# A change to a kernel

A Trainium2 kernel in raw Bass. Each change is traced through the code before it is run; then its result is given, and at the end why.

## The inputs

From the reference program:

~~~python
kernel_name = 'mk_pixart_seq_d4_seqx_r8_9d4382'
~~~

The reference program's inputs, by name, type and shape:

~~~text
x: float32 [16, 56, 128]
cond_1024: float32 [16, 128]
ctx_1024: float32 [16, 1500, 128]
L0_xcond_ln_gamma: float32 [128]
L0_xcond_ln_beta: float32 [128]
L0_xcond_Wq: float32 [128, 128]
L0_xcond_Wk: float32 [128, 128]
L0_xcond_Wv: float32 [128, 128]
L0_xcond_router_W: float32 [384, 3]
L0_xcond_router_b: float32 [3]
L0_xcond_e_w1: float32 [3, 384, 256]
L0_xcond_e_b1: float32 [3, 256]
L0_xcond_e_w2: float32 [3, 256, 128]
L0_xcond_e_b2: float32 [3, 128]
L0_xcond_gate_w1: float32 [384, 128]
L0_xcond_gate_b1: float32 [128]
L0_xcond_gate_w2: float32 [128, 128]
L0_xcond_gate_b2: float32 [128]
L0_xcond_out_w: float32 [128, 128]
L0_xcond_out_b: float32 [128]
L1_xcond_Wq: float32 [128, 128]
L1_xcond_bq: float32 [128]
L1_xcond_Wkv: float32 [128, 256]
L1_xcond_bkv: float32 [256]
L1_xcond_Wp: float32 [128, 128]
L1_xcond_bp: float32 [128]
L1_xcond_Wss_q: float32 [128, 256]
L1_xcond_bss_q: float32 [256]
L1_xcond_Wss_kv: float32 [128, 256]
L1_xcond_bss_kv: float32 [256]
L2_xcond_W_mod: float32 [128, 768]
L2_xcond_b_mod: float32 [768]
L2_xcond_W_qkv: float32 [128, 384]
L2_xcond_b_qkv: float32 [384]
L2_xcond_W_proj: float32 [128, 128]
L2_xcond_b_proj: float32 [128]
L2_xcond_W_qc: float32 [128, 128]
L2_xcond_b_qc: float32 [128]
L2_xcond_W_kvc: float32 [128, 256]
L2_xcond_b_kvc: float32 [256]
L2_xcond_W_cproj: float32 [128, 128]
L2_xcond_b_cproj: float32 [128]
L2_xcond_W_mlp1: float32 [128, 512]
L2_xcond_b_mlp1: float32 [512]
L2_xcond_W_mlp2: float32 [512, 128]
L2_xcond_b_mlp2: float32 [128]
L3_xcond_ln1_g: float32 [128]
L3_xcond_ln1_b: float32 [128]
L3_xcond_aff1_w: float32 [128, 256]
L3_xcond_aff1_b: float32 [256]
L3_xcond_ln2_g: float32 [128]
L3_xcond_ln2_b: float32 [128]
L3_xcond_aff2_w: float32 [128, 256]
L3_xcond_aff2_b: float32 [256]
L3_xcond_sa_qw: float32 [128, 128]
L3_xcond_sa_qb: float32 [128]
L3_xcond_sa_kw: float32 [128, 128]
L3_xcond_sa_kb: float32 [128]
L3_xcond_sa_vw: float32 [128, 128]
L3_xcond_sa_vb: float32 [128]
L3_xcond_sa_ow: float32 [128, 128]
L3_xcond_sa_ob: float32 [128]
L3_xcond_ca_qw: float32 [128, 128]
L3_xcond_ca_qb: float32 [128]
L3_xcond_ca_kw: float32 [128, 128]
L3_xcond_ca_kb: float32 [128]
L3_xcond_ca_vw: float32 [128, 128]
L3_xcond_ca_vb: float32 [128]
L3_xcond_ca_ow: float32 [128, 128]
L3_xcond_ca_ob: float32 [128]
L3_xcond_ffn_w1: float32 [128, 512]
L3_xcond_ffn_b1: float32 [512]
L3_xcond_ffn_w2: float32 [512, 128]
L3_xcond_ffn_b2: float32 [128]
~~~

## The kernel

This version passes the check below. Parts that the changes do not touch are left out, as marked.

~~~python
from collections import namedtuple
from contextlib import ExitStack
import concourse.bass as bass
from concourse import mybir
F32 = mybir.dt.float32
F16 = mybir.dt.float16
ALU = mybir.AluOpType
ACT = mybir.ActivationFunctionType
AX = mybir.AxisListType
B, T, D = 16, 56, 128
S = 1500
C = 12
KC = S // C
NT = 3
TC = C // NT
TK = S // NT
# ... lines 17 to 20 left out
PW = 2 * T
NP = NH // 2
R = B * T
HR = R // 2
RT = R // PW
E = 3
DFF = 4 * D
# ... lines 28 to 31 left out
UNITS = NP * NT
# ... lines 33 to 36 left out
MISC = [("T", 0), ("T", 1), ("T", 2), ("K", 0), ("K", 1), ("K", 2), ("V", 0), ("V", 1), ("V", 2)]
# ... lines 38 to 41 left out
HB = B // 2
# ... lines 43 to 53 left out
WEIGHTS = [
    "L0_xcond_Wq", "L0_xcond_Wk", "L0_xcond_Wv", "L0_xcond_gate_w1", "L0_xcond_gate_w2", "L0_xcond_out_w",
    "L0_xcond_router_W",
# ... lines 57 to 64 left out
VECTORS = [
    "L0_xcond_ln_gamma", "L0_xcond_ln_beta", "L0_xcond_gate_b1", "L0_xcond_gate_b2", "L0_xcond_out_b",
    "L0_xcond_e_b1", "L0_xcond_e_b2",
# ... lines 68 to 82 left out
HIDDEN = [("hid", j) for j in range(DFF // D)]
# ... lines 84 to 92 left out
MODULATION = {1: (Q_SCALE, Q_SHIFT), 2: (SCALE_A, SHIFT_A), 3: None, 4: (SCALE_M, SHIFT_M), 5: (GAMMA_1, BETA_1),
# ... lines 94 to 97 left out
def chain_steps():
# ... lines 99 to 102 left out
    for stage, layer, u in CHAIN_ORDER:
        chain, was = [], None
        for kind, arg in CHAINS[stage, layer]:
# ... lines 106 to 113 left out
            chain.append(Step(stage, layer, u, kind, arg, counted("step_ready"), done, fed))
# ... lines 115 to 119 left out
def cross_plan(layer):
    plan = {}
    for chain, first in ((STEPS["entry" if layer == 1 else "self", layer, 1], 1), (STEPS["cross", layer, 0], HB + 1)):
        for n, step in enumerate(chain):
            plan[first + n // 2, CHAIN_SLOTS[n % 2]] = step
    return plan
def self_plan(layer):
    plan = {}
    for chain, first in ((STEPS["cross", layer - 1, 1], 0), (STEPS["self", layer, 0], HB + 1)):
        for n, step in enumerate(chain):
            plan[first + n // 2, 2 * (n % 2)] = step
    free = []
    for b in range(B - 2):
        due = -(-len(AHEAD) * (b + 1) // (B - 2))
        free += [(b, place) for place in (1, 0, 2) if (b, place) not in plan][:due - len(free)]
    plan.update(zip(sorted(free), AHEAD))
    order = sorted(plan)
    return {at: (plan[at], plan[order[n - 1]] if n else None) for n, at in enumerate(order)}
# ... lines 138 to 140 left out
def build(nc, x, cond, ctx, w, out, layers=4):
    with ExitStack() as stack:
        sems = {}
        def sem(name):
            if name not in sems:
                sems[name] = stack.enter_context(nc.semaphore(name))
            return sems[name]
        def sb(name, shape, dt=F32):
            return stack.enter_context(nc.sbuf_tensor(name, shape, dt))
        PS = stack.enter_context(nc.psum_tensor("PS", [128, 8, 512], F32))
        W = {}
# ... lines 152 to 154 left out
        for name in FIRST_WEIGHTS:
            W[name] = first_w[:, at:at + w[name].shape[1]].unsqueeze(1)
            at += w[name].shape[1]
        for name in WEIGHTS:
            if name not in FIRST_WEIGHTS:
                rows, cols = w[name].shape
                W[name] = sb(name, [128, rows // 128, cols])
        w1 = sb("w1", [128, E, 3, 2 * D])
        w2 = sb("w2", [128, E, 2, D])
        place, nv = {}, 0
        for name in VECTORS:
            place[name] = nv
# ... lines 167 to 172 left out
        vec = sb("vec", [128, nv])
        router_b = sb("router_b", [128, E])
        std8 = sb("std8", [PW, 2, RT // 2])
        rstd8 = sb("rstd8", [PW, 2, RT // 2])
        def col(name, k=0):
            return vec[:, place[name] + k:place[name] + k + 1]
        half = sb("half", [128, 8])
        ident = sb("ident", [128, 128])
        ident16 = sb("ident16", [128, 128], F16)
        mean_w = sb("mean_w", [128, 128])
        mask16 = sb("mask16", [128, NH])
        mask = sb("mask", [128, 2])
        head_mask = sb("head_mask", [128, 2])
        head_one = sb("head_one", [128, 2])
        to_dims = sb("to_dims", [128, 2, D])
        to_sums = sb("to_sums", [128, 2, D])
        parity = sb("parity", [PW, 2])
# ... lines 190 to 195 stand in the diff
        siluT = sb("siluT", [128, B])
        mod = sb("mod", [128, NM, B])
        X = sb("X", [128, R])
        A_first = sb("A_first", [128, 4, R])
        A = [A_first[:, k, :] for k in range(4)] + [sb(f"A{i}", [128, R]) for i in range(4, 10)]
        CEN, SQ, XH = A[0], A[1], A[3]
        OALL = sb("OALL", [128, R])
        cx = sb("cx", [KC, 2, C, D])
        cxT = sb("cxT", [128, S])
        v_sb = sb("v_sb", [KC, 2, C, NP, VW])
        cx0 = [cx[:, 0, :, :], cx[:, 1, :, :]]
        cx0 += [v_sb[:, p, :, :, :].rearrange("p c r w -> p (c r w)")[:, 0:C * D].rearrange("p (c d) -> p c d", c=C)
                for p in range(2)]
        xrows = cxT[0:PW, 0:RT * D].rearrange("p (k d) -> p k d", k=RT)
# ... lines 210 to 227 left out
        mx = sb("mx", [PW, NP, NT])
# ... lines 229 to 234 left out
        q_split = sb("q_split", [128, 2, HB * PW], F16)
        qh, ql = [q_split[:, k, :].rearrange("p (b h t) -> p b h t", b=HB, h=2) for k in range(2)]
# ... lines 237 to 239 left out
        ev_rows = sb("ev_rows", [T, D])
# ... lines 241 to 246 left out
        v2_b = A[0][0:PW, 0:4 * D].rearrange("p (a s d) -> p a s d", a=2, s=2)
# ... lines 248 to 250 left out
        hidden = w1[:, :, :, :].rearrange("p e k n -> p (e k n)")[:, 0:4 * HR]
        hid_h = [hidden[:, k * HR:(k + 1) * HR] for k in range(4)]
        out_rows = [t[0:PW, 0:RT // 2 * D].rearrange("p (k d) -> p k d", d=D) for t in A[7:9]]
        s_mx = sb("s_mx", [T, NH])
        def ge(eng, name, value=1):
            if not (isinstance(value, int) and value <= 0):
                eng.wait_ge(sem(name), value)
# ... lines 258 to 291 left out
        def pair(k):
            return PS[:, 2 * k:2 * k + 2, 0:HR]
        def halves(t):
            return t.rearrange("p (u r) -> p u r", u=2) if isinstance(t, bass.AP) else t[:, :].rearrange("p (u r) -> p u r", u=2)
        def hcols(t, u):
            return t[:, u * HR:(u + 1) * HR]
        def hbatch(t):
            return t.rearrange("p (b t) -> p b t", b=HB)
        def hspread(k, u):
            return mod[:, k, HB * u:HB * u + HB].unsqueeze(2).to_broadcast([128, HB, T])
        def by_batch(t):
            return t[:, :].rearrange("p (b t) -> p b t", b=B)
        def spread(k):
            return mod[:, k, :].unsqueeze(2).to_broadcast([128, B, T])
        block = stack.enter_context(nc.Block())
        def cross_of(layer):
            if layer == 1:
                return dict(n=0, norm=0, mod=True, kw=W["L1_xcond_Wkv"][:, 0, 0:D], vw=W["L1_xcond_Wkv"][:, 0, D:2 * D],
                            kb=col("L1_xcond_bkv", 0), vb=col("L1_xcond_bkv", 1),
                            ow=W["L1_xcond_Wp"][:, 0, :], ob=col("L1_xcond_bp"))
            if layer == 2:
                return dict(n=1, norm=1, mod=False, kw=W["L2_xcond_W_kvc"][:, 0, 0:D],
                            vw=W["L2_xcond_W_kvc"][:, 0, D:2 * D],
                            kb=col("L2_xcond_b_kvc", 0), vb=col("L2_xcond_b_kvc", 1),
                            ow=W["L2_xcond_W_cproj"][:, 0, :], ob=col("L2_xcond_b_cproj"))
            return dict(n=2, norm=None, mod=False, kw=W["L3_xcond_ca_kw"][:, 0, :], vw=W["L3_xcond_ca_vw"][:, 0, :],
                        kb=col("L3_xcond_ca_kb"), vb=col("L3_xcond_ca_vb"),
                        ow=W["L3_xcond_ca_ow"][:, 0, :], ob=col("L3_xcond_ca_ob"))
        CROSS_Q = {
            1: (W["L1_xcond_Wq"][:, 0, :], col("L1_xcond_bq")),
            2: (W["L2_xcond_W_qc"][:, 0, :], col("L2_xcond_b_qc")),
            3: (W["L3_xcond_ca_qw"][:, 0, :], col("L3_xcond_ca_qb")),
# ... lines 324 to 326 left out
        SELF = {
            2: (0, [W["L2_xcond_W_qkv"][:, 0, k * D:(k + 1) * D] for k in range(3)],
                [col("L2_xcond_b_qkv", k) for k in range(3)],
                W["L2_xcond_W_proj"][:, 0, :], col("L2_xcond_b_proj")),
            3: (1, [W[f"L3_xcond_sa_{k}w"][:, 0, :] for k in "qkv"],
                [col(f"L3_xcond_sa_{k}b") for k in "qkv"],
                W["L3_xcond_sa_ow"][:, 0, :], col("L3_xcond_sa_ob")),
        }
        FFN = {
# ... lines 336 to 339 left out
        LNS = [("x_in", 0), ("x0", 0), ("x1", 1), ("x2_self", 1), ("x2_cross", 1), ("x2", 0), ("x3_cross", 0)]
        def vector_loads(eng, names, signal):
            for name in names:
# ... lines 343 to 345 left out
                n, k = place[name], v.shape[0] // 128
                eng.dma_start(vrows[n:n + k, :], v.rearrange("(k p) -> k p", p=128)).then_inc(sem(signal), 16)
        @block.sync
        def _(sp):
# ... lines 350 to 353 left out
            sp.dma_start(router_b[:, :], w["L0_xcond_router_b"].rearrange("(o e) -> o e", o=1).to_broadcast([128, E]))\
# ... lines 355 to 359 left out
            for layer in range(layers):
                n0 = B * (layer - 1)
                def fetch(dst, b, signal):
                    rows = ctx[bass.ds(b, 1)].rearrange("o (p c) d -> (o p) c d", p=KC)
                    for lo, hi in CX_ROWS:
                        sp.dma_start(dst[lo:hi], rows[lo:hi]).then_inc(sem(signal), 16)
# ... lines 366 to 377 left out
                if layer == 0:
# ... lines 379 to 390 left out
                    for a in range(2):
                        for r in range(64 * a, 64 * a + 2):
                            sp.dma_start(k_st[r:r + 1, :, :, :].rearrange("o p k s -> o (p k) s"),
                                         ones_row.unsqueeze(1).to_broadcast([1, 2 * QUAD, S])).then_inc(sem("k_ones"), 16)
# ... lines 395 to 398 left out
                def k_out(batch, t):
# ... lines 400 to 402 left out
                    for j, part in enumerate(PARTS):
                        src = (k_hi, k_lo)[part]
# ... lines 405 to 415 left out
                def q_out(u):
                    ge(sp, "q_split", 2 * (layer - 1) + u + 1)
                    for j, part in enumerate(Q_PART_OF):
                        src = (qh, ql)[part]
                        sp.dma_start(q_dram[:, :, j, HB * u:HB * u + HB, :], src.rearrange("p b h t -> p b (h t)"))\
                          .then_inc(sem("q_out"), 16)
                def q_stack(u, rows=(0, 1)):
                    lo, hi = HB * u, HB * u + HB
# ... lines 424 to 490 left out
        def _(pool):
            pool.memset(ident[:, :], 0.0).then_inc(sem("ident_zero"), 1)
            pool.memset(mean_w[:, :], 1.0 / D).then_inc(sem("consts"), 1)
# ... lines 494 to 518 left out
            def self_copies(layer):
# ... lines 520 to 530 left out
                for b in range(B):
                    ge(pool, *STEPS["cross", layer - 1, b // HB][-1].done)
                    copies((b, b // 2, b % 2))
                    if HB <= b < HB + NT:
                        split_keys(layer, (0, 0, 0), b - HB)
                    if b >= B - NT:
                        split_keys(layer, (1, 0, 1), b - (B - NT))
            def split_keys(layer, batch, t):
# ... lines 539 to 541 left out
                ge_known(pool, ("k_full_done", NT * n + t + 1), (f"k_out{t}", WRITTEN * n))
                pool.tensor_copy(k_hi[:, cols], k_full[:, p, cols]).then_inc(sem("k_hi_done"), 1)
                ge_known(pool, ("k_hi_done", NT * n + t + 1))
                pool.tensor_tensor(k_lo[:, cols], k_full[:, p, cols], k_hi[:, cols], ALU.subtract)\
                    .then_inc(sem("k_lo_done"), 1)
            def split_first(layer):
                for b in range(2):
                    for t in range(NT):
                        split_keys(layer, (b, 0, b), t)
            def cross_copies(layer, rest):
                cr = cross_of(layer)
                n0 = B * cr["n"]
                def copies(batch):
# ... lines 555 to 562 left out
                    if cr["mod"]:
                        ge(pool, "cxT_done", NT * (b - 1))
                        pool.tensor_copy(mod_b[:, p, :], mod[:, KV_SCALE:KV_SHIFT + 1, bass.ds(b, 1)]
                                         .rearrange("p k o -> p (k o)")).then_inc(sem("mod_copied"), 1)
                def normalise(batch):
# ... lines 568 to 570 left out
                    for c in range(C):
                        last = pool.tensor_scalar(cx[:, p, c, :], cx[:, p, c, :], norm_b[:, p, 0, c:c + 1],
                                                  norm_b[:, p, 1, c:c + 1], ALU.subtract, ALU.mult)
# ... lines 574 to 583 left out
                def attend(batch, following, behind, third):
# ... lines 585 to 587 left out
                    if behind:
                        for t in range(NT):
# ... lines 590 to 612 left out
        def _(act):
            for name in FIRST_WEIGHTS:
                act.dma_start(W[name][:, :, :], w[name].rearrange("(k p) n -> p k n", p=128))\
                   .then_inc(sem("w_first"), 16)
            def norm_steps(k):
                for u in range(2):
                    act.wait_ge(sem("ln_centred"), 2 * k + u + 1)
                    act.activation(halves(SQ)[:, u, :], halves(CEN)[:, u, :], ACT.Square).then_inc(sem("ln_squared"), 1)
                for u in range(2):
                    act.wait_ge(sem("ln_var"), 2 * k + u + 1)
                    act.activation(std8[:, u, :], PS[0:PW, 4 + u, 0:RT // 2], ACT.Sqrt,
                                   bias=eps[0:PW, LNS[k][1]:LNS[k][1] + 1]).then_inc(sem("ln_std"), 1)
            norm_steps(0)
            act.wait_ge(sem("turned"), 1)
            for u in range(2):
                act.wait_ge(sem("ln_done"), u + 1)
                act.activation(halves(A[4])[:, u, :], halves(XH)[:, u, :], ACT.Identity, scale=col("L0_xcond_ln_gamma"),
                               bias=col("L0_xcond_ln_beta")).then_inc(sem("nx_done"), 1)
            act.wait_ge(sem("turned"), 2)
            act.activation(silu_t[:, :], condT[:, :], ACT.Tanh, scale=0.5).then_inc(sem("cond_tanh"), 1)
            def copy_ctx(batch, t):
                b, i, p, r = batch
                act.wait_ge(sem("cxT0_ready"), NT * b + t + 1)
                if t == 0:
                    ge(act, "s0_ready", b)
                act.activation(cxT[:, TK * t:TK * t + TK], PS[:, 6, 0:TK], ACT.Copy).then_inc(sem("cxT0_done"), 1)
# ... lines 639 to 645 left out
            def l0_exp(batch):
                b, i, p, r = batch
                act.wait_ge(sem("neg0_done"), b + 1)
                act.activation(p0[:, p, :].rearrange("q (t k) -> q t k", t=NT), PS[0:T, 3 * p:3 * p + 3, 0:TK], ACT.Exp,
                               bias=neg0[:, p:p + 1], accum_out=sum0[:, p:p + 1]).then_inc(sem("p0_done"), 1)
# ... lines 651 to 654 left out
            def l0_first(n):
                for t in range(NT):
# ... lines 657 to 671 left out
            def preparation(layer):
                cr = cross_of(layer)
                n0 = B * cr["n"]
                def misc(batch, k, bank=MISC_BANK):
# ... lines 676 to 678 left out
                    if kind == "T":
                        act.wait_ge(sem("cxT_ready"), NT * n + t + 1)
                        dst = cxT[:, TK * t:TK * t + TK]
                        if cr["mod"]:
                            if t == 0:
                                act.wait_ge(sem("mod_copied"), b + 1)
                            act.activation(dst, PS[:, bank, 0:TK], ACT.Identity, scale=mod_b[:, p, 0:1],
                                           bias=mod_b[:, p, 1:2]).then_inc(sem("cxT_done"), 1)
                        else:
                            act.activation(dst, PS[:, bank, 0:TK], ACT.Copy).then_inc(sem("cxT_done"), 1)
                    elif kind == "K":
                        act.wait_ge(sem("k_ready"), NT * n + t + 1)
                        ge(act, "k_lo_done", NT * (n - 2) + t + 1)
                        act.activation(k_full[:, p, TK * t:TK * t + TK], PS[:, bank, 0:TK], ACT.Identity, bias=cr["kb"])\
                           .then_inc(sem("k_full_done"), 1)
                    else:
                        act.wait_ge(sem("v_ready"), NT * n + t + 1)
                        act.activation(v_sb[:, p, TC * t:TC * t + TC, :, 0:2 * DH],
                                       PS[0:KC, bank, :].rearrange("p (c r d) -> p c r d", c=TC, r=NP), ACT.Copy)\
                           .then_inc(sem("v_done"), 1)
                return misc
            act.wait_ge(sem("stats_done"), B)
            for k in range(2):
                if k == 1:
                    act.wait_ge(sem("rstd_done"), 1)
                act.activation(std_all[:, :, :], var_all[:, :, :], ACT.Sqrt, bias=eps[0:KC, k:k + 1])\
                   .then_inc(sem("std_done"), 1)
            for e in range(E):
                act.wait_ge(sem("router_shifted"), e + 1)
# ... lines 708 to 722 stand in the diff
            act.activation(halves(A[7]), pair(0), ACT.Tanh, bias=half[:, 7:8], scale=0.25).then_inc(sem("gate_tanh"), 1)
            def evacuate(step, bank):
                if step.kind == "var":
                    act.wait_ge(sem(step.ready[0]), step.ready[1])
                    act.activation(std8[:, step.u, :], PS[0:PW, bank, 0:RT // 2], ACT.Sqrt,
                                   bias=eps[0:PW, LNS[step.arg][1]:LNS[step.arg][1] + 1]).then_inc(sem("step_done_act"), 1)
                elif step.kind == "hid":
                    act.wait_ge(sem(step.ready[0]), step.ready[1])
                    act.activation(hid_h[step.arg], PS[:, bank, 0:HR], ACT.Identity, bias=col(FFN[step.layer][1], step.arg))\
                       .then_inc(sem("step_done_act"), 1)
            def work_on(step):
                if step.kind == "mean":
                    act.wait_ge(sem(step.done[0]), step.done[1])
                    act.activation(sq_h, cen_h, ACT.Square).then_inc(sem("step_fed_act"), 1)
# ... lines 737 to 739 left out
            def q_high(layer, u, h):
# ... lines 741 to 744 left out
                act.activation(qh[:, :, h, :], hbatch(cq_h), ACT.Copy, scale=mask[:, h:h + 1]).then_inc(sem("q_high"), 1)
# ... lines 746 to 779 left out
            def self_attention(layer):
# ... lines 781 to 793 left out
                def beside(b, place):
                    if (b[0], place) in SELF_PLAN[layer]:
                        item, _ = SELF_PLAN[layer][b[0], place]
# ... lines 797 to 828 left out
        def _(pe):
            mm = pe.matmul
            def linear(dst, weights, rows, signal):
                for u in range(2):
                    for k, (wt, r) in enumerate(zip(weights, rows)):
                        last = mm(dst[:, u, :], wt, r(u), start=(k == 0), stop=(k == len(rows) - 1))
                last.then_inc(sem(signal), 1)
            def half_of(t):
                return lambda u: halves(t)[:, u, :]
# ... lines 838 to 842 left out
            def norm_steps(k):
# ... lines 844 to 846 left out
                for u in range(2):
                    mm(pair(0)[:, u, :], mean_w[:, :], halves(X)[:, u, :], start=True, stop=True).then_inc(sem("ln_mean"), 1)
                for u in range(2):
                    pe.wait_ge(sem("ln_squared"), 2 * k + u + 1)
                    for j in range(RT // 2):
                        r = (RT // 2 * u + j) * PW
                        last = mm(PS[0:PW, 4 + u, j:j + 1], SQ[:, r:r + PW], mean_w[:, 0:1], start=True, stop=True)
                    last.then_inc(sem("ln_var"), 1)
                for u in range(2):
                    pe.wait_ge(sem("ln_rstd"), 2 * k + u + 1)
                    for j in range(RT // 2):
                        last = mm(PS[:, 2 + u, j * PW:(j + 1) * PW], rstd8[:, u, j:j + 1].to_broadcast([PW, 128]),
# ... lines 859 to 867 left out
            pe.transpose(PS[:, 7, 0:D], W["L0_xcond_Wk"][:, 0, :], ident[:, :]).then_inc(sem("wkT_ready"), 1)
            for u in range(2):
                pe.wait_ge(sem("nx_done"), u + 1)
                mm(pair(2)[:, u, :], W["L0_xcond_Wq"][:, 0, :], half_of(A[4])(u), start=True, stop=True)\
                    .then_inc(sem("q0_ready"), 1)
            pe.wait_ge(sem("turned"), 3)
            for u in range(2):
                pe.wait_ge(sem("q0_done"), u + 1)
                mm(pair(1)[:, u, :], wkT[:, :], half_of(A[5])(u), start=True, stop=True)\
                    .then_inc(sem("qk_ready"), 1)
            def modulations():
# ... lines 879 to 882 left out
                for name, m in MODS:
                    for j in range(m):
                        rhs = condT if name.startswith("L3") else siluT
                        last = mm(PS[:, 7, k * B:(k + 1) * B], W[name][:, 0, j * D:(j + 1) * D], rhs[:, :],
# ... lines 887 to 889 left out
            def turn_ctx(batch, t):
# ... lines 891 to 893 left out
                ge(pe, "cxT0_done", NT * b + t)
# ... lines 895 to 897 left out
            def l0_scores(batch):
                b, i, p, r = batch
                pe.wait_ge(sem("qk_copied"), b + 1)
                pe.wait_ge(sem("cxT0_done"), NT * (b + 1))
                for t in range(NT):
                    last = mm(PS[0:T, 3 * p + t, 0:TK], qk_b[:, p, :], cxT[:, TK * t:TK * t + TK], start=True, stop=True)
# ... lines 904 to 916 left out
            def l0_evidence(batch):
                b, i, p, r = batch
                pe.wait_ge(sem("p0T_done1"), b + 1)
                for c in range(C):
                    last = mm(PS[0:T, 7, 0:D], pT0[:, c * T:(c + 1) * T], cx0[r][:, c, :], start=(c == 0), stop=(c == C - 1))
# ... lines 922 to 924 left out
            def l0_first(n):
                for t in range(NT):
# ... lines 927 to 943 left out
            def preparation(layer):
                cr = cross_of(layer)
                n0 = B * cr["n"]
                def misc(batch, k, bank=MISC_BANK, behind_step=None):
# ... lines 948 to 952 left out
                    if k == 0:
                        ge(pe, "v_done", NT * n)
                    else:
                        was, wt = MISC[k - 1]
                        if was == "K":
                            pe.wait_ge(sem("k_full_done"), NT * n + wt + 1)
                        else:
                            ge(pe, {"T": "cxT_done", "V": "v_done"}[was], NT * n + wt + 1)
# ... lines 961 to 967 left out
                            last = pe.transpose(PS[:, bank, c * KC:(c + 1) * KC], cx[:, p, TC * t + c, :],
                                                ident[0:KC, 0:KC])
                        last.then_inc(sem("cxT_ready"), 1)
                    elif kind == "K":
                        pe.wait_ge(sem("cxT_done"), NT * n + t + 1)
                        mm(PS[:, bank, 0:TK], cr["kw"], cxT[:, TK * t:TK * t + TK], start=True, stop=True)\
                            .then_inc(sem("k_ready"), 1)
                    else:
                        pe.wait_ge(sem("cxT_done"), NT * n + t + 1)
                        for c in range(TC):
                            k0 = (TC * t + c) * KC
                            last = mm(PS[0:KC, bank, c * D:(c + 1) * D], cxT[:, k0:k0 + KC], cr["vw"],
                                      start=True, stop=True)
                        last.then_inc(sem("v_ready"), 1)
# ... lines 982 to 995 stand in the diff
                    pe.wait_ge(sem("router_logits"), 1)
# ... lines 997 to 1008 stand in the diff
                if layers > 1:
                    ahead(misc1, AHEAD[3 * k + 1:3 * k + 2], DENSE_BANK)
                if k >= 2 and k % 2 == 0:
                    e = k // 2 - 1
                    ge(pe, "hid_done", k)
                    ge(pe, "expert_done" if e else "router_logits", e if e else 3)
                    linear(pair(3), [w2[:, e, j, :] for j in range(2)], [half_of(OALL), half_of(A[3])], "expert_ready")
                if layers > 1:
                    ahead(misc1, AHEAD[3 * k + 2:3 * k + 3], DENSE_BANK)
            pe.wait_ge(sem("hid_done"), 2 * E + 1)
            if layers > 1:
                ge(pe, "v_done", 2 * NT - 1)
            linear(pair(0), [W["L0_xcond_gate_w2"][:, 0, :]], [half_of(OALL)], "gate_ready")
            pe.wait_ge(sem("expert_done"), E)
            linear(pair(3), [W["L0_xcond_out_w"][:, 0, :]], [half_of(A[6])], "delta_ready")
            def evacuated(layer, batch, k):
                kind, t = MISC[k]
                return {"T": "cxT_done", "K": "k_full_done", "V": "v_done"}[kind], NT * (B * (layer - 1) + batch[0]) + t + 1
            def multiply(step, bank):
                kind, layer, u = step.kind, step.layer, step.u
                f = FFN.get(layer)
                dst = PS[:, bank, 0:HR]
# ... lines 1031 to 1038 left out
                if kind == "out":
                    wt = cross_of(layer)["ow"] if step.stage == "cross" else SELF[layer][3]
                    last = mm(dst, wt, hcols(A[5], u), start=True, stop=True)
                elif kind == "mean":
                    last = mm(dst, mean_w[:, :], hcols(X, u), start=True, stop=True)
                elif kind == "var":
                    for j in range(RT // 2):
                        last = mm(PS[0:PW, bank, j:j + 1], sq_h[:, j * PW:(j + 1) * PW], mean_w[:, 0:1], start=True, stop=True)
                elif kind == "spread":
                    for j in range(RT // 2):
                        last = mm(PS[:, bank, j * PW:(j + 1) * PW], rstd8[:, u, j:j + 1].to_broadcast([PW, 128]),
                                  ident[0:PW, 0:PW], start=True, stop=True)
                elif kind == "hid":
                    last = mm(dst, W[f[0]][:, 0, step.arg * D:(step.arg + 1) * D], hcols(A[4], u), start=True, stop=True)
                elif kind == "ffn":
                    for j in range(4):
                        last = mm(dst, W[f[2]][:, j, :], hid_h[j], start=(j == 0), stop=(j == 3))
                elif kind == "q":
                    last = mm(dst, SELF[layer + 1][1][0], hcols(A[4], u), start=True, stop=True)
                elif kind == "k":
                    last = mm(dst, SELF[layer + 1][1][1], hcols(A[4], u), start=True, stop=True)
                elif kind == "cq":
                    last = mm(dst, CROSS_Q[layer][0], cq_input(layer, u), start=True, stop=True)
                else:
                    for j in range(RT // 2):
                        last = pe.transpose(PS[0:PW, bank, j * D:(j + 1) * D],
                                            X[:, u * HR + j * PW:u * HR + (j + 1) * PW], ident[:, :])
                last.then_inc(sem("step_ready"), 1)
            def cross(layer):
# ... lines 1068 to 1072 left out
                pe.wait_ge(sem("v_done"), NT * (n0 + 2) - 1)
# ... lines 1074 to 1078 left out
                def unit(batch, u, joined=None):
# ... lines 1080 to 1091 left out
                    mm(PS[0:PW, MX_BANK + u % MX_RING, 0:TK], q_mx[64 * a:64 * a + ROWS, p, k, :],
                       k_st[64 * a:64 * a + ROWS, p, k, TK * t:TK * t + TK], start=True, stop=True)\
                        .then_inc(sem("max_ready"), 1)
                def shift(batch):
# ... lines 1096 to 1098 left out
                    for r in range(NP):
                        a, k = r // QUAD, r % QUAD
                        last = mm(PS[64 * a:64 * a + 2, MX_BANK, k * PW:k * PW + PW], msplit[:, r, :],
                                  ident16[0:PW, 0:PW], start=True, stop=True, skip_group_check=True)
                    last.then_inc(sem("shift_ready"), 1)
                def values(batch, c):
# ... lines 1105 to 1107 left out
                    if c % TC == 0:
                        pe.wait_ge(sem("v_done"), NT * (n0 + b) + c // TC + 1)
                    if c == 0:
                        ge(pe, "attn_read", n0 + b)
                    for r in range(NP):
                        j, k = r % 4, r // 4
                        last = mm(PS[32 * j:32 * j + VW, PV_BANK, k * PW:k * PW + PW], v_sb[:, p, c, r, :],
# ... lines 1115 to 1117 left out
                def join_pair(i, following):
# ... lines 1119 to 1121 left out
                    for k, rows in enumerate((to_dims, to_sums)):
                        for r in range(2):
                            last = mm(PS[:, JOIN_BANK, k * PW:k * PW + PW], rows[:, r, :],
                                      acc[:, r, :, :].rearrange("p a t -> p (a t)"), start=(r == 0), stop=(r == 1))
                    last.then_inc(sem("pair_ready"), 1)
                def scores(batch, c):
# ... lines 1128 to 1134 left out
                    for k in range(QUAD):
                        for a in range(2):
                            last = mm(PS[0:KC, (2 * c + a) % SC_RING, k * PW:k * PW + PW],
# ... lines 1138 to 1178 left out
            def self_attention(layer):
                s, wts, _, ow, _ = SELF[layer]
# ... lines 1181 to 1190 left out
                def front(batch, before=None):
# ... lines 1192 to 1195 left out
                    mm(PS[0:PW, 6, 0:D], xn_b[:, p, :, :].rearrange("p j t -> p (j t)"), wts[2], start=True, stop=True)\
                        .then_inc(sem("sv_ready"), 1)
                    ge(pe, "ss_shifted", n - 1)
                    for u in range(2):
# ... lines 1200 to 1202 left out
                        last = mm(PS[0:T, 2 * p + u, 0:HR], q_b[:, p, :],
                                  km_b[:, p, NP * u:NP * u + NP, :].rearrange("p h t -> p (h t)"), start=True, stop=True)
                    last.then_inc(sem("ss_ready"), 1)
                def values(batch):
                    b, i, p = batch
                    ge_ahead(pe, ("spT_done", B * s + b + 1))
                    for k in range(2):
                        for h in range(2):
                            for g in range(NG):
                                wt = (v2_b[:, p, h, :], pair_mask[:, h, :])[k]
                                last = mm(PS[32 * g:32 * g + 32, 7, k * T:(k + 1) * T], wt[:, 32 * g:32 * g + 32],
# ... lines 1214 to 1216 left out
                def beside(b, place):
                    if (b[0], place) in SELF_PLAN[layer]:
                        item, was = SELF_PLAN[layer][b[0], place]
# ... lines 1220 to 1251 left out
        def _(dve):
            chain = [0]
            def then(instruction):
                chain[0] += 1
                instruction.then_inc(sem("dve_chain"), 1)
                dve.wait_ge(sem("dve_chain"), chain[0])
            dve.wait_ge(sem("xT_ready"), 1)
            dve.tensor_copy(halves(X), pair(0)).then_inc(sem("x_in"), 1)
            def norm_steps(k):
                for u in range(2):
                    dve.wait_ge(sem("ln_mean"), 2 * k + u + 1)
                    dve.tensor_tensor(halves(CEN)[:, u, :], halves(X)[:, u, :], PS[:, u, 0:HR], ALU.subtract)\
# ... lines 1264 to 1267 left out
                for u in range(2):
                    dve.wait_ge(sem("ln_spread"), 2 * k + u + 1)
                    dve.tensor_tensor(halves(XH)[:, u, :], halves(CEN)[:, u, :], PS[:, 2 + u, 0:HR], ALU.mult)\
# ... lines 1271 to 1273 left out
            dve.tensor_copy(vec[:, :], PS[:, 5, 0:nv]).then_inc(sem("turned"), 1)
            dve.wait_ge(sem("condT_ready"), 1)
            dve.tensor_copy(condT[:, :], PS[:, 6, 0:B]).then_inc(sem("turned"), 1)
            dve.wait_ge(sem("wkT_ready"), 1)
            dve.tensor_copy(wkT[:, :], PS[:, 7, 0:D]).then_inc(sem("turned"), 1)
            def modulate(dst, scale, shift, signal, k):
                dve.wait_ge(sem("ln_done"), 2 * (k + 1))
                then(dve.tensor_tensor(by_batch(dst), by_batch(XH), spread(scale), ALU.mult))
                dve.tensor_tensor(by_batch(dst), by_batch(dst), spread(shift), ALU.add).then_inc(sem(signal), 1)
            dve.wait_ge(sem("cond_tanh"), 1)
            dve.wait_ge(sem("turned"), 2)
            then(dve.scalar_tensor_tensor(out=siluT[:, :], in0=silu_t[:, :], scalar=1.0, in1=condT[:, :],
                                          op0=ALU.add, op1=ALU.mult))
            dve.tensor_scalar(siluT[:, :], siluT[:, :], 0.5, None, ALU.mult).then_inc(sem("silu_done"), 1)
            for u in range(2):
                dve.wait_ge(sem("q0_ready"), u + 1)
                dve.tensor_scalar(halves(A[5])[:, u, :], pair(2)[:, u, :], float(D) ** -0.5, None, ALU.mult)\
                   .then_inc(sem("q0_done"), 1)
            for u in range(2):
                dve.wait_ge(sem("qk_ready"), u + 1)
                dve.tensor_copy(halves(A[5])[:, u, :], pair(1)[:, u, :])\
# ... lines 1295 to 1297 left out
            dve.tensor_reduce(mask16[:, :], ident[:, :].rearrange("p (h d) -> p h d", h=NH), AX.X, ALU.add)\
               .then_inc(sem("dve_consts"), 1)
            then(dve.tensor_reduce(mask[:, :], ident[:, :].rearrange("p (g h d) -> p h g d", g=NP, h=2), AX.XY, ALU.add))
            dve.wait_ge(sem("consts"), 7)
            then(dve.tensor_reduce(parity[:, :], ident[0:PW, 0:PW].rearrange("p (j k) -> p j k", j=2), AX.X, ALU.add))
            for h in range(HG):
                dve.tensor_copy(pair_mask[:, h // 2, :].rearrange("p (g m d) -> p g m d", g=NG, m=HG)[:, :, h, :],
                                parity[:, h % 2:h % 2 + 1].unsqueeze(2).to_broadcast([PW, NG, DH]))\
                   .then_inc(sem("dve_consts"), 1)
            tiles = ident[:, :].rearrange("p (j i) -> p j i", j=4)
            for h in range(2):
                dve.tensor_reduce(head_mask[:, h:h + 1], tiles[:, :, DH * h:DH * h + DH], AX.XY, ALU.add)
                last = dve.tensor_reduce(head_one[:, h:h + 1], tiles[:, :, 2 * DH + h:2 * DH + h + 1], AX.XY, ALU.add)
            then(last)
            dve.tensor_tensor(head_mask[:, :], head_mask[:, :], head_one[:, :], ALU.add).then_inc(sem("dve_consts"), 1)
            for k in range(2):
                mine = slice(64 * k, 64 * k + 64)
                dve.tensor_copy(to_dims[:, k, mine].rearrange("p (j i) -> p j i", j=4), tiles[:, :, 0:2 * DH])\
                   .then_inc(sem("dve_consts"), 1)
                dve.tensor_copy(to_sums[:, k, mine].rearrange("p (j h d) -> p j h d", j=4, h=2),
# ... lines 1318 to 1325 stand in the diff
                then(dve.tensor_scalar(vec[:, m0 + k:m0 + k + 1], vec[:, m0 + k:m0 + k + 1], 1.0, None, ALU.add))
            def read_modulations():
                dve.wait_ge(sem("mod_ready"), 1)
                dve.tensor_tensor(mod[:, :, :], PS[:, 7, 0:NM * B].rearrange("p (k b) -> p k b", k=NM),
                                       vec[:, m0:m0 + NM].unsqueeze(2).to_broadcast([128, NM, B]), ALU.add).then_inc(sem("mod_done"), 1)
                dve.wait_ge(sem("mod_done"), 1)
                for ga, be, ln in ((GAMMA_1, BETA_1, "L3_xcond_ln1"), (GAMMA_2, BETA_2, "L3_xcond_ln2")):
                    then(dve.scalar_tensor_tensor(out=mod[:, be, :], in0=mod[:, ga, :], scalar=col(ln + "_b"),
                                                  in1=mod[:, be, :], op0=ALU.mult, op1=ALU.add))
                    dve.tensor_scalar(mod[:, ga, :], mod[:, ga, :], col(ln + "_g"), None, ALU.mult).then_inc(sem("mod_done"), 1)
            def row_stats(batch):
                b, i, p, r = batch
                dve.wait_ge(sem(f"cx0_loaded{r}"), LOADED * (i + 1))
                for c in range(C):
                    last = dve.bn_stats(stats[:, c, :], cx0[r][:, c, :])
                last.then_inc(sem("bn_done"), 1)
            def l0_max(batch):
# ... lines 1343 to 1347 left out
                dve.tensor_scalar(neg0[:, p:p + 1], neg0[:, p:p + 1], -1.0, None, ALU.mult).then_inc(sem("neg0_done"), 1)
# ... lines 1349 to 1364 left out
            def l0_evidence(batch):
# ... lines 1366 to 1370 left out
                dve.tensor_scalar(ev_rows[:, :], PS[0:T, 7, 0:D], rec0[:, p:p + 1], None, ALU.mult)\
# ... lines 1372 to 1374 left out
                dve.wait_ge(sem("bn_done"), 1)
                l0_max(n)
                join_stats(n)
                keep_stats(n)
                read_modulations()
            def l0_both(b, n):
                row_stats(n)
                l0_recip(b)
                dve.wait_ge(sem("bn_done"), n[0] + 1)
                l0_max(n)
                l0_evidence(b)
                join_stats(n)
                keep_stats(n)
            def l0_last(b):
# ... lines 1389 to 1394 stand in the diff
            dve.wait_ge(sem("evid_ready"), 1)
# ... lines 1396 to 1403 stand in the diff
            then(dve.tensor_tensor(A[3][:, :], A[3][:, :], A[2][:, :], ALU.max))
            for e in range(E):
                dve.tensor_tensor(A[e][:, :], A[e][:, :], A[3][:, :], ALU.subtract).then_inc(sem("router_shifted"), 1)
            def router_probs():
                dve.wait_ge(sem("router_exp"), E)
                then(dve.tensor_tensor(A[9][:, :], A[0][:, :], A[1][:, :], ALU.add))
                then(dve.tensor_tensor(A[9][:, :], A[9][:, :], A[2][:, :], ALU.add))
                then(dve.reciprocal(A[9][:, :], A[9][:, :]))
                for e in range(E):
# ... lines 1413 to 1420 stand in the diff
                                         op0=ALU.add, op1=ALU.mult).then_inc(sem("hid_done"), 1)
                if k == 1:
                    router_probs()
                if k >= 2 and k % 2 == 0:
                    e = k // 2 - 1
                    then(dve.tensor_scalar(halves(A[9]), pair(3), 0.5, col("L0_xcond_e_b2", e), ALU.mult, ALU.add)
                         if e else
                         dve.tensor_scalar(halves(A[6]), pair(3), 0.5, col("L0_xcond_e_b2", e), ALU.mult, ALU.add))
                    if e == 0:
                        dve.tensor_tensor(A[6][:, :], A[6][:, :], A[0][:, :], ALU.mult).then_inc(sem("expert_done"), 1)
                    else:
                        then(dve.tensor_tensor(A[9][:, :], A[9][:, :], A[e][:, :], ALU.mult))
                        dve.tensor_tensor(A[6][:, :], A[6][:, :], A[9][:, :], ALU.add).then_inc(sem("expert_done"), 1)
                    dve.wait_ge(sem("expert_done"), e + 1)
            dve.wait_ge(sem("delta_ready"), 1)
            then(dve.tensor_scalar(halves(A[8]), pair(3), col("L0_xcond_out_b"), None, ALU.add))
            dve.wait_ge(sem("gate_tanh"), 1)
            then(dve.scalar_tensor_tensor(out=A[8][:, :], in0=A[7][:, :], scalar=1.0, in1=A[8][:, :],
                                          op0=ALU.add, op1=ALU.mult))
            dve.scalar_tensor_tensor(out=X[:, :], in0=A[8][:, :], scalar=0.5, in1=X[:, :],
                                     op0=ALU.mult, op1=ALU.add).then_inc(sem("x0"), 1)
            dve.wait_ge(sem("x0"), 1)
            def feed(step):
                layer, u = step.layer, step.u
                if step.stage == "cross":
                    dve.wait_ge(sem("attn_out"), PAIRS * (layer - 1) + PAIRS // 2 * (u + 1))
                    bias = cross_of(layer)["vb"]
                else:
                    dve.wait_ge(sem("so_out"), B * (layer - 2) + HB * (u + 1))
                    bias = SELF[layer][2][2]
                dve.tensor_scalar(hcols(A[5], u), hcols(OALL, u), bias, None, ALU.add).then_inc(sem("step_fed"), 1)
            def evacuate(step, bank):
                kind, layer, u = step.kind, step.layer, step.u
                src, xs = PS[:, bank, 0:HR], hcols(X, u)
# ... lines 1455 to 1461 left out
                if kind in ("out", "ffn"):
                    if kind == "out":
                        bias = cross_of(layer)["ob"] if step.stage == "cross" else SELF[layer][4]
                    else:
                        bias = col(FFN[layer][3])
                    gate = {("self", "out"): GATE_A, ("cross", "ffn"): GATE_M}.get((step.stage, kind)) if layer == 2 else None
                    if gate is None:
                        dve.scalar_tensor_tensor(out=xs, in0=src, scalar=bias, in1=xs, op0=ALU.add, op1=ALU.add)\
                           .then_inc(sem("step_done"), 1)
                    else:
                        dve.tensor_scalar(xh_h, src, bias, None, ALU.add).then_inc(sem("step_done"), 1)
                        dve.wait_ge(sem("step_done"), step.done[1])
                        then(dve.tensor_tensor(hbatch(xh_h), hbatch(xh_h), hspread(gate, u), ALU.mult))
                        dve.tensor_tensor(xs, xs, xh_h, ALU.add).then_inc(sem("step_fed"), 1)
                elif kind == "mean":
                    dve.tensor_tensor(cen_h, xs, src, ALU.subtract).then_inc(sem("step_done"), 1)
                elif kind == "spread":
                    dve.tensor_tensor(xh_h, cen_h, src, ALU.mult).then_inc(sem("step_done"), 1)
                    if MODULATION[step.arg]:
                        scale, shift = MODULATION[step.arg]
                        dst = hbatch(hcols(A[4], u))
                        dve.wait_ge(sem("step_done"), step.done[1])
                        then(dve.tensor_tensor(dst, hbatch(xh_h), hspread(scale, u), ALU.mult))
                        dve.tensor_tensor(dst, dst, hspread(shift, u), ALU.add).then_inc(sem("step_fed"), 1)
                elif kind == "q":
                    dve.tensor_scalar(hcols(A[5], u), src, SELF[layer + 1][2][0], QSCALE, ALU.add, ALU.mult)\
                       .then_inc(sem("step_done"), 1)
                elif kind == "k":
                    dve.tensor_scalar(hcols(A[6], u), src, SELF[layer + 1][2][1], None, ALU.add).then_inc(sem("step_done"), 1)
                elif kind == "cq":
                    dve.tensor_scalar(cq_h, src, CROSS_Q[layer][1], QSCALE, ALU.add, ALU.mult).then_inc(sem("step_done"), 1)
                else:
                    dve.tensor_copy(out_rows[u], PS[0:PW, bank, :].rearrange("p (k d) -> p k d", d=D))\
                       .then_inc(sem("step_done"), 1)
            def q_low(layer, u):
                n = 2 * (layer - 1) + u
                ge(dve, "q_out", WRITTEN * n)
                for h in range(2):
                    dve.wait_ge(sem("q_high"), 2 * n + h + 1)
                    last = dve.scalar_tensor_tensor(out=ql[:, :, h, :], in0=hbatch(cq_h), scalar=mask[:, h:h + 1],
                                                    in1=qh[:, :, h, :], op0=ALU.mult, op1=ALU.subtract)
                last.then_inc(sem("q_split"), 1)
            def cross(layer):
# ... lines 1505 to 1513 left out
                def shift_split(batch):
# ... lines 1515 to 1520 left out
                    step(dve.tensor_scalar(msplit[:, :, 0], mneg[:, :], -1.0, None, ALU.mult), 2)
                    dve.scalar_tensor_tensor(out=msplit[:, :, 1], in0=mneg[:, :], scalar=-1.0, in1=msplit[:, :, 0],
                                             op0=ALU.mult, op1=ALU.subtract).then_inc(sem("split_done"), 1)
# ... lines 1524 to 1529 left out
                def finish(batch):
# ... lines 1531 to 1534 left out
                    dve.tensor_scalar(acc[:, :, p, :], pv[:, :, 0, :], head_mask[:, 0:1], None, ALU.mult)\
                       .then_inc(sem("acc_first"), 1)
                    dve.wait_ge(sem("acc_first"), n + 1)
                    dve.scalar_tensor_tensor(out=acc[:, :, p, :], in0=pv[:, :, 1, :], scalar=head_mask[:, 1:2],
                                             in1=acc[:, :, p, :], op0=ALU.mult, op1=ALU.add).then_inc(sem("attn_read"), 1)
                def divide(i):
# ... lines 1541 to 1544 left out
                    dve.tensor_tensor(OALL[:, bass.ds(i * PW, PW)], PS[:, JOIN_BANK, 0:PW], orec[:, :], ALU.mult)\
# ... lines 1546 to 1580 left out
            def self_attention(layer):
                s, _, bs, _, ob = SELF[layer]
                def front(batch):
# ... lines 1584 to 1586 left out
                    dve.tensor_tensor(v2_b[:, p, :, :], PS[0:PW, 6, 0:D].unsqueeze(1).to_broadcast([PW, 2, D]),
                                      pair_mask[:, :, :], ALU.mult).then_inc(sem("sv_done"), 1)
# ... lines 1589 to 1598 left out
                def back(batch):
# ... lines 1600 to 1604 left out
                    dve.tensor_tensor(rows_of(OALL, b), PS[:, 7, 0:T], orec[:, 0:T], ALU.mult).then_inc(sem("so_out"), 1)
# ... lines 1606 to 1653 left out
~~~

## The check

Each version is built for the chip and then run in the instruction-level simulator with its race detector on. The run must end, and the outputs must be finite and agree with the reference within bounds. A version can fail by a data race, a semaphore race, a deadlock, NaN or inf, wrong values, a read of memory that it has not written, or a refusal by the build. The simulator fills memory that was never written with NaN and refuses most reads of bytes that still belong to an earlier tile.

## Change 1, to the kernel above

~~~diff
--- before.py
+++ after.py
@@ -190,6 +190,7 @@
         pair_mask = sb("pair_mask", [PW, 2, D])
         eps = sb("eps", [128, 2])
         wkT = sb("wkT", [128, D])
+        anchors = sb("anchors", [128, 2 * E + 1 + E, B])
         cond_sb = sb("cond_sb", [B, D])
         condT = sb("condT", [128, B])
         silu_t = sb("silu_t", [128, B])
@@ -708,15 +709,12 @@
                 act.activation(A[e][:, :], A[e][:, :], ACT.Exp).then_inc(sem("router_exp"), 1)
             misc1 = preparation(1)
             for k in range(2 * E + 1):
-                bias = col("L0_xcond_e_b1", k) if k < 2 * E else col("L0_xcond_gate_b1")
                 if layers > 1:
                     ahead(misc1, AHEAD[3 * k:3 * k + 1], DENSE_BANK)
-                act.wait_ge(sem("hid_ready"), k + 1)
+                act.wait_ge(sem("hid_z"), k + 1)
                 if k:
                     ge(act, "hid_done", k)
-                act.activation(halves(A[7]), pair(1 + k % 2), ACT.Identity, bias=bias).then_inc(sem("hid_z"), 1)
-                act.activation(halves(A[8]), pair(1 + k % 2), ACT.Tanh, bias=half[:, k:k + 1], scale=0.5)\
-                   .then_inc(sem("hid_tanh"), 1)
+                act.activation(A[8][:, :], A[7][:, :], ACT.Tanh, scale=0.5).then_inc(sem("hid_tanh"), 1)
                 if layers > 1:
                     ahead(misc1, AHEAD[3 * k + 1:3 * k + 3], DENSE_BANK)
             act.wait_ge(sem("gate_ready"), 1)
@@ -982,14 +980,22 @@
                 return misc
             l0_batches(l0_first, l0_both, l0_last, pe)
             pe.wait_ge(sem("w_loaded"), 16 * (len(WEIGHTS) - len(FIRST_WEIGHTS) + 2 * E))
+            ge(pe, "cxT0_done", NT * B)
+            by_anchor = [w1[:, k // 2, 2, (k % 2) * D:(k % 2 + 1) * D] for k in range(2 * E)]
+            by_anchor.append(W["L0_xcond_gate_w1"][:, 2, :])
+            by_anchor += [W["L0_xcond_router_W"][:, 2, e:e + 1].to_broadcast([128, 128]) for e in range(E)]
+            for k, wt in enumerate(by_anchor):
+                last = mm(PS[:, 6, k * B:(k + 1) * B], wt, condT[:, :], start=True, stop=True)
+            last.then_inc(sem("anchors_ready"), 1)
             pe.wait_ge(sem("evT_done"), B)
             linear(pair(0), [W["L0_xcond_Wv"][:, 0, :]], [half_of(A[6])], "evid_ready")
             pe.wait_ge(sem("evid_done"), 1)
-            anchor = lambda u: condT[:, u * 8:(u + 1) * 8].unsqueeze(2).to_broadcast([128, B // 2, T])
-            comb = [half_of(A[4]), half_of(A[5]), anchor]
+            comb = [half_of(A[4]), half_of(A[5])]
             for e in range(E):
                 rw = W["L0_xcond_router_W"]
-                linear(pair(1 + e), [rw[:, k, e:e + 1].to_broadcast([128, 128]) for k in range(3)], comb, "router_ready")
+                if e == E - 1:
+                    pe.wait_ge(sem("anchors_done"), 3)
+                linear(pair(1 + e), [rw[:, k, e:e + 1].to_broadcast([128, 128]) for k in range(2)], comb, "router_ready")
             misc1 = preparation(1)
             for k in range(2 * E + 1):
                 if k == 0:
@@ -997,12 +1003,11 @@
                 elif k == 1:
                     pe.wait_ge(sem("router_logits"), 2)
                 else:
-                    ge(pe, "hid_tanh", k - 1)
                     ge(pe, "hid_z", k - 1)
                 if k < 2 * E:
-                    wts = [w1[:, k // 2, j, (k % 2) * D:(k % 2 + 1) * D] for j in range(3)]
+                    wts = [w1[:, k // 2, j, (k % 2) * D:(k % 2 + 1) * D] for j in range(2)]
                 else:
-                    wts = [W["L0_xcond_gate_w1"][:, j, :] for j in range(3)]
+                    wts = [W["L0_xcond_gate_w1"][:, j, :] for j in range(2)]
                 if layers > 1:
                     ahead(misc1, AHEAD[3 * k:3 * k + 1], DENSE_BANK)
                 linear(pair(1 + k % 2), wts, comb, "hid_ready")
@@ -1318,8 +1323,6 @@
                                 tiles[:, :, 2 * DH:VW].unsqueeze(3).to_broadcast([128, 4, 2, DH]))\
                    .then_inc(sem("dve_consts"), 1)
             dve.wait_ge(sem("turned"), 1)
-            then(dve.tensor_scalar(half[:, 0:6], vec[:, place["L0_xcond_e_b1"]:place["L0_xcond_e_b1"] + 6], 0.5, None, ALU.mult))
-            then(dve.tensor_scalar(half[:, 6:7], col("L0_xcond_gate_b1"), 0.5, None, ALU.mult))
             then(dve.tensor_scalar(half[:, 7:8], col("L0_xcond_gate_b2"), 0.5, None, ALU.mult))
             m0 = place["L1_xcond_bss_q"]
             for k in (Q_SCALE, KV_SCALE, SCALE_A, SCALE_M):
@@ -1389,6 +1392,18 @@
                 l0_recip(b)
                 l0_evidence(b)
             l0_batches(l0_first, l0_both, l0_last, dve)
+            dve.wait_ge(sem("anchors_ready"), 1)
+            e1 = place["L0_xcond_e_b1"]
+            for lo, n, bias in ((0, 2 * E, vec[:, e1:e1 + 2 * E]), (2 * E, 1, col("L0_xcond_gate_b1")),
+                                (2 * E + 1, E, router_b[:, :])):
+                dve.tensor_tensor(anchors[:, lo:lo + n, :], PS[:, 6, lo * B:(lo + n) * B].rearrange("p (k b) -> p k b", k=n),
+                                  bias.unsqueeze(2).to_broadcast([128, n, B]), ALU.add).then_inc(sem("anchors_done"), 1)
+            def add_anchor(dst, src, k):
+                return dve.tensor_tensor(dst.rearrange("p (u b t) -> p u b t", u=2, t=T),
+                                         src.rearrange("p u (b t) -> p u b t", t=T),
+                                         anchors[:, k, :].rearrange("p (u b) -> p u b", u=2).unsqueeze(3)
+                                         .to_broadcast([128, 2, HB, T]), ALU.add)
+            dve.wait_ge(sem("anchors_done"), 3)
             for k in range(2):
                 dve.wait_ge(sem("std_done"), k + 1)
                 dve.reciprocal(rstd_all[:, k, :, :], std_all[:, :, :]).then_inc(sem("rstd_done"), 1)
@@ -1396,8 +1411,7 @@
             dve.tensor_copy(halves(A[5]), pair(0)).then_inc(sem("evid_done"), 1)
             for e in range(E):
                 dve.wait_ge(sem("router_ready"), e + 1)
-                dve.tensor_scalar(halves(A[e]), pair(1 + e), router_b[:, e:e + 1], None, ALU.add)\
-                   .then_inc(sem("router_logits"), 1)
+                add_anchor(A[e], pair(1 + e), 2 * E + 1 + e).then_inc(sem("router_logits"), 1)
             dve.wait_ge(sem("router_logits"), E)
             dve.wait_ge(sem("evid_ready"), 1)
             then(dve.tensor_tensor(A[3][:, :], A[0][:, :], A[1][:, :], ALU.max))
@@ -1413,8 +1427,11 @@
                     last = dve.tensor_tensor(A[e][:, :], A[e][:, :], A[9][:, :], ALU.mult)
                 then(last)
             for k in range(2 * E + 1):
+                dve.wait_ge(sem("hid_ready"), k + 1)
+                ge(dve, "hid_done", k)
+                add_anchor(A[7][:, :], pair(1 + k % 2), k).then_inc(sem("hid_z"), 1)
+                dve.wait_ge(sem("hid_z"), k + 1)
                 dve.wait_ge(sem("hid_tanh"), k + 1)
-                dve.wait_ge(sem("hid_z"), k + 1)
                 if k >= 2 and k % 2 == 0:
                     ge(dve, "expert_ready", k // 2)
                 dve.scalar_tensor_tensor(out=(OALL, A[3])[k % 2][:, :], in0=A[8][:, :], scalar=1.0, in1=A[7][:, :],
~~~

### Trace

1. Hunks in order.
 - New SBUF tensor `anchors` [128, 10, 16] F32, 640 bytes per partition.
 - ACT dense loop: the `Identity` copy out of `pair(1 + k % 2)` goes, and the `Tanh` now reads `A[7]` after `hid_z`.
 - PE, before evidence: ten matmuls into bank 6, columns 0:160, then `anchors_ready`; `comb` loses its third operand; router e = 2 waits `anchors_done` 3.
 - PE dense loop: the `hid_tanh` wait goes and the weight lists shrink to two.
 - DVE constants: `half[:, 0:7]` is no longer filled.
 - DVE after the L0 batches: three adds from bank 6 into `anchors`, `anchors_done` to 3, and helper `add_anchor`.
 - DVE router: `add_anchor` replaces `tensor_scalar`.
 - DVE dense loop: waits `hid_ready`, then `hid_done`, writes `A[7]`, raises `hid_z`.

2. Are the anchor operands in place? `w1` is [128, 3, 3, 256]; k = 0 takes `w1[:, 0, 2, 0:128]`, k = 3 takes `w1[:, 1, 2, 128:256]`, k = 5 takes `w1[:, 2, 2, 128:256]`. Index 6 is gate block 2, and 7 to 9 are router columns 0 to 2 broadcast to 128. All follow `pe.wait_ge(sem("w_loaded"), ...)`. `condT` was written with the second `turned`, and PE earlier executes `pe.wait_ge(sem("turned"), 3)`. Every operand has a writer before the read.

3. Is bank 6 free at that point? ACT's `copy_ctx` reads `PS[:, 6, 0:TK]` and increments `cxT0_done` once per third, 3·16 = 48 in all; the new `ge(pe, "cxT0_done", NT * B)` waits for 48. Scores use `3 * p + t`, banks 0 to 5, and evidence uses bank 7. The early `condT` read of bank 6 is covered by `turned`. The banks of the probability transposes and of the evidence transpose are in left-out lines. The former are consumed before the last evidence matmul through `p0T_done1`. The latter is awaited by `evT_done` only after the anchor matmuls, so a placement in bank 6 would matter; the printed lines do not show one.

4. Do ten `start=True` groups in one bank damage each other? The Trainium skill's PSUM page says such a matmul clears the bits of the whole bank and not its data. Each group is a single matmul in disjoint columns, and nothing accumulates later. Index 0 lands in 0:16, 5 in 80:96, 9 in 144:160, all intact. The increment is on the last matmul, and PE matmuls complete in order.

5. Next user of bank 6: `pair(0)` is banks 0 and 1, router e = 0 banks 2 and 3, e = 1 banks 4 and 5, e = 2 banks 6 and 7. The line `pe.wait_ge(sem("anchors_done"), 3)` precedes e = 2. All three DVE adds have completed by then, so there is neither overwrite nor collision.

6. DVE adds: slices (0, 6), (6, 1), (7, 3) give bank 6 columns 0:96, 96:112, 112:160. Each has one PSUM input and one SBUF input, shapes [128, n, 16]. The biases are six `e_b1` columns (the removed line read the same six), the gate column, and `router_b`. When was `router_b` loaded? Its semaphore's line is left out. Formerly the first read followed `router_ready`, and the waits on that path are PE waits up to `w_loaded`, then `evT_done`, then `evid_done`. The new read follows `anchors_ready`, behind the same PE waits up to `w_loaded`. `evT_done`, `evid_done` and the DVE's `std_done`, `evid_ready` and `router_ready` waits drop from in front, and ACT's printed code before `std_done` waits for `stats_done` and, before the second one, for `rstd_done`. No printed line shows the load depending on any of them.

7. Shapes in `add_anchor`: dst 896 columns becomes [128, 2, 8, 56]; src `pair` [128, 2, 448] becomes [128, 2, 8, 56] with bank step 512; anchors 16 becomes [128, 2, 8, 1], broadcast along 56. Column u·448 + b·56 + t gets batch 8u + b, which is the removed `condT[:, u * 8:(u + 1) * 8]` mapping. Three free dimensions fit the `tensor_tensor` layout, three 3-D patterns by the DVE operand page of the Trainium skill, since partitions are counted apart. `A[0..2]` are APs already, and `A[7][:, :]` is made one. Is `anchors` visible when read? `dve.wait_ge(sem("anchors_done"), 3)` stands before any use.

8. Arithmetic: `A[7]` becomes z + b with the anchor included; `Tanh` at 0.5 gives tanh((z + b)/2), equal to the old bias of 0.5·b. The consumer still forms (tanh + 1)·`A[7]`. The last ACT read of `half` is column 7, whose fill stays.

9. Dense loop, PE against DVE banks. k = 0: `pair(1)` after `router_logits` 1. k = 1: `pair(2)` after `router_logits` 2. k = 2: `pair(1)` after `hid_z` 1, which is the completed DVE read at trip 0. k = 6: `pair(1)` after `hid_z` 5, the read at trip 4. ACT no longer reads these banks, so the dropped `hid_tanh` wait guards nothing. Expert output in `pair(3)` at k = 2 still waits `router_logits` 3.

10. `A[7]` and `A[8]`: at trip 1 DVE writes `A[7]` after `hid_done` 1 and after having waited `hid_tanh` 1 in trip 0, so both old readers are finished. ACT writes `A[8]` at trip 1 after `hid_z` 2 and `hid_done` 1, with the DVE read of the old value complete. `hid_z` is now raised by DVE alone, once per trip, so its counts have one source. After the loop, gate waits `hid_done` 7, which follows the final read of `pair(1)`.

11. Can the new order cycle? Trip k on DVE needs `hid_ready` k + 1. For k = 2 to 5 PE waits `hid_z` k - 1 in front of linear k and issues the piece `AHEAD[3k]` before it, whose predecessor ACT evacuates in its trip k - 1 tail after tanh k - 1. ACT evacuates 3k before waiting `hid_z` k + 1. At k = 2 PE issues piece 7, then the expert after `hid_done` 2 from DVE trip 1; DVE trip 2 has raised `hid_z` 3 before it waits `expert_ready` 1. At k = 4, `expert_done` 1 came from trip 2. At k = 6 DVE needs `expert_ready` 3, which PE reaches after `hid_done` 6 and `expert_done` 2, both raised in earlier DVE trips. Upstream, DVE waits `anchors_ready` after its batches, PE having finished its own; router e = 2 waits `anchors_done`, raised before DVE reaches `evid_ready`. The chain always advances.

12. `OALL` and `A[3]` keep `expert_ready` ahead of overwriting; trip 2 waits 1 before writing `OALL`. Space grows by 640 bytes, with no total available from the printed lines.

13. Forecast: every printed hazard closes. The riskiest access is the anchor matmul into bank 6, closed by `ge(pe, "cxT0_done", NT * B)` before it and by the `anchors_done` wait after it. The unseen evidence-transpose bank and the SBUF total are what doubt remains. A pass is expected.

Verdict before the run: it passes the check (chance of passing: 85 in 100).

### Result

The version passed the check. It also gave the right result on a Trainium2 chip.

## Why change 1 passed

A near version failed with a data race:

~~~text
RaceCondition: Single-core race (core 0)
WRITE(A7) without proper synchronization with prior op READ(A7) which is DVE instruction #539, but this WRITE is only synchronized with DVE instructions through #538.
Prior Instruction I-27243 : DVE TensorScalarPtr wait:S[hid_tanh]>=1 out=[dt.float32@OALL_set:[[896, 128], [1, 896]]] in=[dt.float32@A8_set:[[896, 128], [1, 896]], 1, dt.float32@A7_set:[[896, 128], [1, 896]]] op0=AluOpType.add reverse0=False op1=AluOpType.mult reverse1=False apply_transpose=False is_tensor_scalar_addr=False is_scalar_tensor_tensor=True is_tensor_tensor_scan=False negate_second_output=False  update:S[hid_done]++1
[cut]
~~~

From that version to this one:

~~~diff
--- before.py
+++ after.py
@@ -1429,4 +1429,5 @@
             for k in range(2 * E + 1):
                 dve.wait_ge(sem("hid_ready"), k + 1)
+                ge(dve, "hid_done", k)
                 add_anchor(A[7][:, :], pair(1 + k % 2), k).then_inc(sem("hid_z"), 1)
                 dve.wait_ge(sem("hid_z"), k + 1)
~~~

The easiest place to break is the reuse of `A[7]` in the DVE dense loop. Before the change ACT wrote `A[7]`, behind `ge(act, "hid_done", k)`. Now DVE writes it with `add_anchor(A[7][:, :], pair(1 + k % 2), k)`, and the last reader of the old value is DVE's own `scalar_tensor_tensor` of the previous trip, which raises `hid_done`. Both sit on one queue, but program order alone does not satisfy the check.

The near version lacks `ge(dve, "hid_done", k)`. Its message names `READ(A7)` as DVE instruction #539, waiting `S[hid_tanh]>=1` and updating `S[hid_done]++1`: the consumer of trip 0. The flagged WRITE is synchronized only through #538, so it is the `add_anchor` of trip 1. With the line, trip 1 waits `hid_done` 1 and trip 6 waits `hid_done` 6, so each read has completed before the overwrite. The rule follows from the message: a DVE write over bytes an earlier DVE instruction reads needs a wait from which that instruction's completion follows, or an explicit drain.

Bank 6 is the other new reuse. `ge(pe, "cxT0_done", NT * B)` (48) stands before the anchor matmuls, and `pe.wait_ge(sem("anchors_done"), 3)` before router e = 2 writes banks 6 and 7.

The trace in hindsight. The forecast was right. Step 10 decided it: it tied the DVE write of `A[7]` to `hid_done` 1, the very wait whose absence raises the near version's race. Step 3 left the evidence-transpose bank open, step 6 the `router_b` load and step 12 the SBUF total, all on left-out lines; the pass settles the space and shows no fault from the other two in the simulated run. The chip run gave the right result.

To carry over. When a buffer's writer moves onto the engine that also reads it, check that the next write still waits on the completion semaphore of the previous trip's read; sharing one DVE queue does not satisfy this check.
